# Transformer block: layer norm, normalised sigmoid attention, feed-forward network

A Trainium2 kernel in raw Bass for eight cores, and a series of changes to it. Each change is traced through the code, then its result is given.

The kernel projects K, V and Q from 512-token blocks with weights centred by `fold`, while `stats_tile` computes each token's variance from `xrb`. `att0_block` runs sigmoid attention for query tile 0 on the block just projected; `att_rest` then runs tiles 1 to 3 on K and V chunks streamed through `kring` and `vring`, and `merge` weaves in the projection and feed-forward items. `att_batch` emits its score matmuls and sigmoids first and then the previous batch's value matmuls, kept in `self.pend`. Row sums are gathered by VectorE adds or by matmuls with ones, and the VectorE sums are split into BF16 `rhi` and `rlo` for the tensor engine. The index `hp` counts pairs of heads; the traces call each pair a head. Compute instructions and DMAs go through `emit`, which raises a semaphore per engine or DMA stream and waits only for the tokens its caller lists.

## The inputs

The reference program's inputs, by name, type and shape, before any split over the cores:

~~~text
L0_attn_x: float32 [2, 8192, 1024]
L0_attn_Wq: float32 [1024, 1024]
L0_attn_Wk: float32 [1024, 1024]
L0_attn_Wv: float32 [1024, 1024]
L0_attn_Wo: float32 [1024, 1024]
L0_ffn_w1_w: float32 [4096, 1024]
L0_ffn_w1_s: float32 [4096]
L0_ffn_w2_w: float32 [4096, 1024]
L0_ffn_w2_s: float32 [4096]
L0_ffn_h1_w: float32 [4096, 4096]
L0_ffn_h1_s: float32 [4096]
L0_ffn_h2_w: float32 [4096, 4096]
L0_ffn_h2_s: float32 [4096]
L0_ffn_w3_w: float32 [1024, 4096]
L0_ffn_w3_s: float32 [1024]
~~~

## The kernel

This version passes the check below. Parts that the changes do not touch are left out, as marked.

~~~python
import numpy as np
from contextlib import ExitStack
import concourse.bass as bass
import concourse.mybir as mybir
from concourse.bass_utils import run_bass_kernel_spmd
F32 = mybir.dt.float32
BF16 = mybir.dt.bfloat16
AF = mybir.ActivationFunctionType
ALU = mybir.AluOpType
D, NH, DH, NCD, DHID, NCH = 1024, 16, 64, 8, 4096, 32
S_ALL, T_OWN = 8192, 2048
QT = 512
NQT = T_OWN // QT
BLK = 512
NBLK = S_ALL // BLK
NKC = S_ALL // 128
CK = 1024
NCK = S_ALL // CK
EPS_LN = 1e-5
EPS_ATT = 1e-6
ATT_SCALE = DH ** -0.5
INV_SQRT2 = 0.7071067811865476
WO0, W12_0, H1_0, H2_0, W3_0, NWB = 0, 2, 18, 50, 82, 90
ENGS = ("pe", "act", "dve", "sy", "gp")
class Item:
    def __init__(self, cost, fn, blk=None, last=False):
        self.w, self.fn, self.blk, self.last = cost, fn, blk, last
class Builder:
    def __init__(self):
        self.nc = bass.Bass("TRN2", target_bir_lowering=False)
        self.ctx = ExitStack()
        self.streams = {e: [] for e in ENGS}
        self.sems, self.cnt = {}, {}
        self.waited = {e: {} for e in ENGS}
    def sem(self, name):
        self.sems[name] = self.ctx.enter_context(self.nc.semaphore(name))
        self.cnt[name] = 0
        return name
    def emit(self, eng, fn, waits=(), inc=None, n=1):
        need = {}
        for s, v in waits:
            if v > self.waited[eng].get(s, 0):
                need[s] = max(v, need.get(s, 0))
        self.waited[eng].update(need)
        wl = [(self.sems[s], v) for s, v in need.items()]
        if inc is None:
            inc = eng
        self.cnt[inc] += n
        h = self.sems[inc]
        def closure(e, fn=fn, wl=wl, h=h, n=n):
            for hw, v in wl:
                e.wait_ge(hw, v)
            fn(e).then_inc(h, n)
        self.streams[eng].append(closure)
        return (inc, self.cnt[inc])
    def dma(self, eng, dst, src, sem, waits=()):
        return self.emit(eng, lambda e: e.dma_start(dst, src), waits, inc=sem, n=16)
    def act(self, out, in_, func, waits, **more):
        return self.emit("act", lambda e: e.activation(out, in_, func, **more), waits)
    def now(self, *engs):
        return [(s, self.cnt[s]) for s in engs if self.cnt[s] > 0]
    def put_off(self, ticks, fn):
        if ticks:
            self.steps.append((self.ticks + ticks, fn))
        else:
            fn()
# ... lines 67 to 72 left out
    def place(self, name, cols, dtype, off_kb, parts=128):
        off = int(off_kb * 1024)
        t = self.nc.alloc_sbuf_tensor_at(name, [parts, cols], dtype, offset=self.base + off)
        return t
    def tensors(self):
        nc = self.nc
        def din(n, s):
            return nc.dram_tensor(n, s, F32, kind="ExternalInput").ap()
# ... lines 81 to 88 left out
        self.out = nc.dram_tensor("out", [NQT, NCD, 128, QT], F32, kind="ExternalOutput").ap()
        self.K_sc = nc.dram_tensor("K_sc", [NCD, 128, S_ALL], BF16).ap()
        self.V_sc = nc.dram_tensor("V_sc", [NCD, 128, S_ALL], BF16).ap()
        self.Q_sc = nc.dram_tensor("Q_sc", [NQT, NCD, 128, QT], BF16).ap()
        self.y1_sc = nc.dram_tensor("y1_sc", [NQT, NCD, 128, QT], F32).ap()
        self.slab = self.ctx.enter_context(nc.sbuf_tensor("slab", [128, 207 * 1024], mybir.dt.uint8))
        self.base = nc.sbuf_base - 207 * 1024
        P = self.place
# ... lines 97 to 110 left out
        def sm(name, cols, dtype=F32):
            nonlocal small
            t = P(name, cols, dtype, small)
            small += -(-cols * (4 if dtype == F32 else 2) // 32) * 32 / 1024
            return t
# ... lines 116 to 129 left out
        assert small <= o, small
        b = o
        self.wf = {}
        self.wbf = {n: P(n + "b", NCD * D, BF16, b + 16 * i) for i, n in enumerate(("wq", "wk", "wv"))}
        self.xTb = [P(f"xTb{i}", NCD * BLK, BF16, b + 48 + 8 * i) for i in range(2)]
        self.xrb = [P(f"xrb{i}", D, F32, b + 64 + 4 * i) for i in range(2)]
        self.kblk = [P(f"kblk{i}", NCD * BLK, BF16, b + 72 + 8 * i) for i in range(2)]
        self.vblk = [P(f"vblk{i}", NCD * BLK, BF16, b + 88 + 8 * i) for i in range(2)]
        self.oacc = P("oacc", NCD * QT, F32, b + 104)
        self.rsacc = P("rsacc", NCD // 2 * 1024, F32, b + 120)
        self.rs64 = P("rs64", NCD // 2 * QT, F32, b + 136)
        self.q0 = P("q0", NCD * QT, BF16, b + 152)
        self.qst = [P("qst0", QT, BF16, b + 160), P("qst1", QT, BF16, b + 163)]
        self.Rb = [P("Rb0", QT, F32, b + 161), P("Rb1", QT, F32, 24)]
        self.stgB = P("stgB", NCD * D, F32, b + 88)
        self.stgA = P("stgA", NCD * D, F32, b + 120)
        self.io = [P(f"io{i}", QT, F32, b + 2 * i) for i in range(4)]
        self.y1b = P("y1b", NCD * QT, BF16, b + 8)
        self.ln2 = P("ln2", NCD * QT, BF16, b + 8)
        self.wring = [P(f"wring{i}", 4096, BF16, b + 16 + 8 * i) for i in range(3)]
# ... lines 150 to 155 left out
        self.f = P("f", NCD * QT, BF16, b + 104)
        self.fsq = P("fsq", NCD * QT, BF16, b + 112)
        self.tmp += [P(f"tmp{i}", QT, F32, b + 136 + 2 * (i - 4)) for i in (4, 5)]
        self.y1sq = [P(f"y1sq{i}", QT, BF16, b + (140 + i if i < 4 else 156 + i)) for i in range(NCD)]
        self.vring = [P(f"vring{i}", CK, BF16, b + 144 + 2 * i) for i in range(4)]
        self.lnm = [P(f"lnm{i}", QT, F32, b + 152 + 2 * i) for i in range(2)]
        self.lnr = [P(f"lnr{i}", QT, F32, b + 156 + 2 * i) for i in range(2)]
        self.rsx = P("rsx", QT, F32, b + 154)
        self.xs = [P(f"xs{i}", QT, F32, b + (64 if i < 4 else 136) + 2 * i) for i in range(NCD)]
        self.qst8 = [P(f"qst8_{i}", QT, BF16, 12 + i) for i in range(8)]
        ps = lambda n, c: self.ctx.enter_context(nc.psum_tensor(n, [128, c], F32))
        self.psS = ps("psS", 2048)
        self.psO = ps("psO", 512)
        self.psF = [ps(f"psF{i}", 512) for i in range(3)]
    def semaphores(self):
        names = ["pe", "act", "dve", "gp", "ld_c", "ld_wf0", "ld_wf1", "ld_wf2", "ld_wf3", "ld_wv0", "ld_wv1", "ld_wv2",
                 "ld_wv3", "ld_wq0", "ld_wq1", "ld_wq2", "ld_wq3",
                 "ld_x0", "ld_x1", "ld_r0", "ld_r1", "ld_w0", "ld_w1", "ld_w2",
                 "ld_k0", "ld_k1", "ld_k2", "ld_k3", "ld_v0", "ld_v1", "ld_v2", "ld_v3", "ld_q0", "ld_q1",
# ... lines 175 to 178 left out
    def bank(self):
        i = self.fq.pop(0)
        return i, self.f_free[i]
    def give(self, i, waits):
        self.f_free[i] = list(waits)
        self.fq.append(i)
    def tslot(self):
        i = self.tn % 6
        self.tn += 1
        return i, self.t_free[i]
    def start(self):
        E = self.emit
        self.fq, self.f_free = [0, 1, 2], [[], [], []]
        E("gp", lambda e: e.memset(self.onesb[:], 1.0))
        E("gp", lambda e: e.memset(self.onesf[:], 1.0))
        self.ones_ok = [E("gp", lambda e: e.memset(self.epsl[:], EPS_LN))]
        self.xfree = [[], []]
        self.load_x(0)
        toks = {}
        quarter = [slice(i * 2 * D, (i + 1) * 2 * D) for i in range(4)]
        toks["wk"] = [self.dma("sy", self.stgA[:, sl], self.wqkv["wk"][:, sl], f"ld_wf{i}")
                      for i, sl in enumerate(quarter)]
        self.rfree = [[], []]
        self.xr_tok = {}
        for t in range(2):
            self.load_r(t)
        toks["wv"] = [self.dma("sy", self.stgB[:, sl], self.wqkv["wv"][:, sl], f"ld_wv{i}")
                      for i, sl in enumerate(quarter)]
        for src, dst in ((self.s1, self.s1b), (self.s2, self.s2b), (self.hs1, self.hs1b),
                         (self.hs2, self.hs2b), (self.ident, self.idt)):
            self.dma("sy", dst[:], src, "ld_c")
        self.c_ok = [self.dma("sy", self.s3b[:], self.s3, "ld_c")]
        self.w_ok["wk"] = self.fold(self.stgA, self.wbf["wk"], toks["wk"], 0)
        for t in range(2):
            self.stats_tile(t)
        toks["wq"] = [self.dma("sy", self.stgA[:, sl], self.wqkv["wq"][:, sl], f"ld_wq{i}", self.w_ok["wk"])
                      for i, sl in enumerate(quarter)]
        self.load_x(1, toks["wv"][-1:])
        items = self.proj_items(0)
        for it in items[:6]:
            it.fn()
        for t in range(2, 4):
            self.stats_tile(t)
        self.w_ok["wv"] = self.fold(self.stgB, self.wbf["wv"], toks["wv"], 1)
        self.stats_rows(0, 4)
        for it in items[6:8]:
            it.fn()
        self.vfree = [list(self.w_ok["wv"]), list(self.w_ok["wv"])]
        for i, it in enumerate(items[8:16]):
            it.fn()
            if i == 1:
                for r in items[16:19]:
                    r.fn()
            if i == 3:
                self.w_ok["wq"] = self.fold(self.stgA, self.wbf["wq"], toks["wq"], 0)
        for i, it in enumerate(items[19:]):
            it.fn()
            if i % 2:
                self.stats_tile(4 + i // 2)
        self.stats_rows(4, 8)
        for src, e_, h_ in ((self.hs1b, self.he1, self.hh1), (self.hs2b, self.he2, self.hh2)):
            E("dve", lambda e, s=src, d=e_: e.tensor_scalar_mul(d[:], s[:], INV_SQRT2), self.c_ok)
            E("dve", lambda e, s=src, d=h_: e.tensor_scalar_mul(d[:], s[:], 0.5), self.c_ok)
    def fold(self, stg, dst, toks, slot):
        o = slot * 1024
        for ic in range(NCD):
            sl = slice(ic * D, (ic + 1) * D)
            cv = self.act(dst[:, sl], stg[:, sl], AF.Copy, [toks[ic // 2]])
            for h in range(2):
                last = self.emit("pe", lambda e, ic=ic, h=h: e.matmul(
                    self.psS[:, o + h * 512:o + h * 512 + 512], self.onesb[:],
                    dst[:, ic * D + h * 512: ic * D + h * 512 + 512],
                    start=(ic == 0), stop=(ic == NCD - 1)), [cv] + self.ones_ok + self.s_free[slot])
        toks = []
        for g in range(4):
            sums = bass.AP(self.psS, o + g * 256, [[2048, 128], [0, NCD], [1, 256]])
            cols = lambda t, g=g: bass.AP(t, g * 256, [[NCD * D, 128], [D, NCD], [1, 256]])
            toks.append(self.emit("dve", lambda e, sums=sums, cols=cols: e.scalar_tensor_tensor(
                cols(dst), sums, -1.0 / D, cols(stg), ALU.mult, ALU.add), [last]))
        self.s_free[slot] = [toks[-1]]
        return toks
    def load_x(self, b, waits=()):
        p = b % 2
        src = self.xT[b if b < NBLK else b - NBLK + 2]
        self.xtok[b] = self.dma("gp", self.xTb[p][:], src, f"ld_x{p}", self.xfree[p] + list(waits))
    def load_r(self, t):
        p = t % 2
        self.xr_tok[t] = self.dma("sy", self.xrb[p][:], self.xr[t], f"ld_r{p}", self.rfree[p])
    def stats_tile(self, t):
        p = t % 2
        E = self.emit
        for h in range(2):
            E("dve", lambda e, h=h: e.bn_stats(self.bns[p][:, h * 6:h * 6 + 6],
                                               self.xrb[p][:, h * 512:h * 512 + 512]), [self.xr_tok[t]])
        self.rfree[p] = self.now("dve")
        if t + 2 < NKC:
            self.load_r(t + 2)
        self.var_ok = E("dve", lambda e: e.bn_aggr(self.mva[:, 2 * t:2 * t + 2], self.bns[p][:, 0:12]),
                        self.now("dve"))
    def stats_rows(self, t0, t1):
        var = bass.AP(self.mva, 2 * t0 + 1, [[2 * NKC, 128], [2, t1 - t0]])
        a = self.act(self.rv[:, t0:t1], var, AF.Ln, [self.var_ok] + self.ones_ok, bias=self.epsl[:, 0:1])
        a = self.act(self.rv[:, t0:t1], self.rv[:, t0:t1], AF.Exp, [a], scale=-0.5)
        d = self.emit("dve", lambda e: e.tensor_scalar_mul(self.rk[:, t0:t1], self.rv[:, t0:t1], ATT_SCALE), [a])
        for t in range(t0, t1):
            self.r_ok[t] = [a, d]
    def proj_items(self, pos):
        E = self.emit
# ... lines 287 to 292 left out
            def mm(e):
                for ic in range(NCD):
                    i = e.matmul(self.psF[bk][:], self.wbf["wk"][:, ic * D + oc * 128: ic * D + oc * 128 + 128],
                                 x[:, ic * BLK:(ic + 1) * BLK], start=(ic == 0), stop=(ic == NCD - 1))
                return i
# ... lines 298 to 332 left out
        def r_diag(j):
            tg = b * 4 + j
            i = j % 2
            rst[j] = E("dve", lambda e: e.tensor_scalar_mul(self.dg[i][:], self.idt[:], self.rv[:, tg:tg + 1]),
                       self.c_ok + self.r_ok[tg] + self.dg_free[i])
# ... lines 338 to 343 left out
        def r_a():
            r_diag(0)
            r_diag(1)
# ... lines 347 to 352 left out
        def r_c():
            r_mm(2, [])
            t = r_mm(3, [])
            a = self.act(Rb[:], self.psF[rst["bk"]][:], AF.Copy, [t] + self.rb_free[pos % 2])
            self.give(rst["bk"], [a])
            self.rb_ok[pos % 2] = [a]
        def q_item(oc):
            bk, fw = self.bank()
            def mm(e):
                for ic in range(NCD):
                    i = e.matmul(self.psF[bk][:], self.wbf["wq"][:, ic * D + oc * 128: ic * D + oc * 128 + 128],
                                 x[:, ic * BLK:(ic + 1) * BLK], start=(ic == 0), stop=(ic == NCD - 1))
                return i
            t = E("pe", mm, [self.xtok[pos], self.w_ok["wq"][oc // 2]] + fw)
            if b == 0:
                d = E("dve", lambda e: e.tensor_mul(self.q0[:, oc * QT:(oc + 1) * QT], self.psF[bk][:], Rb[:]),
                      [t] + self.rb_ok[pos % 2])
                self.q0_ok = [d]
            else:
                i = oc % 2 if pos < NBLK else oc
                dst = (self.qst if pos < NBLK else self.qst8)[i]
                d = E("dve", lambda e: e.tensor_mul(dst[:], self.psF[bk][:], Rb[:]),
                      [t] + self.rb_ok[pos % 2] + self.qst_free[i])
                self.qst_free[i] = [self.dma("sy", self.Q_sc[b, oc], dst[:], f"st_q{i}", [d])]
            self.give(bk, [d])
            self.rb_free[pos % 2] = [d]
            if oc == NCD - 1:
                self.q_done = [t]
                self.x_done(pos)
        if pos < NBLK:
            for oc in range(NCD):
                items.append(Item(8, lambda oc=oc: k_item(oc)))
            for tk in range(4):
                for oh in range(2):
                    items.append(Item(8, lambda tk=tk, oh=oh: v_item(tk, oh)))
        if pos < 2 or pos >= NBLK:
            items += [Item(0, r_a), Item(0, r_b), Item(0, r_c)]
            for oc in range(NCD):
                items.append(Item(8, lambda oc=oc: q_item(oc)))
        return items
    def x_done(self, b):
        self.xfree[b % 2] = self.now("pe")
        if b + 2 < NBLK + 2:
            self.load_x(b + 2)
    def att_batch(self, kt, koff, k_w, vt, voff, v_w, q_ap, q_w, kcg, first, last, add, done, evac=None,
                  rs=None):
        E = self.emit
        rs = rs or (first, last)
        w = self.wn % 3
        self.wn += 1
        sig = []
        for j in range(2):
            def mm(e, j=j):
                for h in range(2):
                    i = e.matmul(self.psS[:, j * 1024 + h * 512: j * 1024 + h * 512 + 512],
                                 kt[h * 64:h * 64 + 64, koff + j * 128: koff + j * 128 + 128],
                                 q_ap[h * 64:h * 64 + 64], start=True, stop=True)
                return i
            t = E("pe", mm, k_w + q_w + self.s_free[j])
            a = self.act(self.wtil[w][:, j * 1024:(j + 1) * 1024], self.psS[:, j * 1024:(j + 1) * 1024], AF.Sigmoid,
                         [t] + self.w_free[w] + self.r_ok[kcg + j], scale=self.rk[:, kcg + j:kcg + j + 1])
            self.s_free[j] = [a]
            sig.append(a)
        s_tok = t
        prev, self.pend = self.pend, None
        if prev is not None:
            prev()
        def pv():
            def mm(e):
                for j in range(2):
                    for h in range(2):
                        i = e.matmul(self.psO[h * 64:h * 64 + 64, :],
                                     vt[:, voff + j * 128 + h * 64: voff + j * 128 + h * 64 + 64],
                                     self.wtil[w][:, j * 1024 + h * 512: j * 1024 + h * 512 + 512],
                                     start=(first and j == 0), stop=(last and j == 1))
                    if add is None:
                        for h in range(2):
                            i = e.matmul(self.psF[bk][h * 64:h * 64 + 64, :], self.onesb[:, 0:64],
                                         self.wtil[w][:, j * 1024 + h * 512: j * 1024 + h * 512 + 512],
                                         start=(rs[0] and j == 0), stop=(rs[1] and j == 1))
                return i
            fw = []
            if add is None:
                if rs[0]:
                    self.rs_bank, fw = self.bank()
                bk = self.rs_bank
            t = E("pe", mm, [sig[1]] + v_w + (self.o_free if first else []) + fw)
            if evac is not None:
                evac(t)
            d = None
            if add is not None:
                d = add(self.wtil[w], sig)
            self.w_free[w] = [t] + ([d] if d else [])
            done(t, d)
        self.pend = pv
        return s_tok
    def att_close(self):
        prev, self.pend = self.pend, None
        if prev is not None:
            prev()
    def adds(self, dst, fresh):
        def add(wt, sig):
            E = self.emit
            if fresh:
                return E("dve", lambda e: e.tensor_tensor(dst, wt[:, 0:1024], wt[:, 1024:2048], ALU.add),
                         [sig[1]] + self.acc_w)
            d = E("dve", lambda e: e.tensor_tensor(dst, dst, wt[:, 0:1024], ALU.add), [sig[0]] + self.now("dve"))
            return E("dve", lambda e: e.tensor_tensor(dst, dst, wt[:, 1024:2048], ALU.add), [sig[1], d])
        return add
    def normalise(self, hp, sums, s_w, o_src, o_w, more=None):
        E = self.emit
        st = {}
        def high():
            st["a"] = self.act(self.rhi[:], sums, AF.Copy, s_w + self.rh_free)
        def low():
            st["d"] = E("dve", lambda e: e.tensor_tensor(self.rlo[:], sums, self.rhi[:], ALU.subtract),
                        [st["a"]] + self.rh_free)
            self.acc_w = [st["a"], st["d"]]
        def total():
            bk, fw = self.bank()
            def mm(e):
                for h in range(2):
                    for s, r in enumerate((self.rhi, self.rlo)):
                        i = e.matmul(self.psF[bk][h * 64:h * 64 + 64, :], self.onesb[:, 0:64],
                                     r[:, h * 512:h * 512 + 512], start=(s == 0), stop=(s == 1))
                return i
            t = E("pe", mm, [st["a"], st["d"]] + fw)
            self.rh_free = [t]
            if more is None:
                r = E("dve", lambda e: e.tensor_scalar_add(self.rec[:], self.psF[bk][:], EPS_ATT),
                      [t] + self.rec_free)
            else:
                r = E("dve", lambda e: e.scalar_tensor_tensor(self.rec[:], self.psF[bk][:], EPS_ATT, more,
                                                              ALU.add, ALU.add), [t] + self.rec_free)
            self.give(bk, [r])
            st["r"] = r
        def divide():
            r = E("dve", lambda e: e.reciprocal(self.rec[:], self.rec[:]), [st["r"]])
            r = E("dve", lambda e: e.tensor_mul(self.obuf[:, hp * QT:(hp + 1) * QT], o_src, self.rec[:]),
                  [r] + o_w + self.ob_free)
            self.rec_free = [r]
            self.otmp_free = [r]
            self.ob_ok = [r]
            self.n_norm += 1
        for k, fn in enumerate((high, low, total, divide)):
            self.put_off(k + 1, fn)
    def att0_block(self, b):
        E = self.emit
        p = b % 2
        end = b == NBLK - 1
        for hp in range(NCD):
            on_pe = hp % 2 == 1
            dst = (self.rs64[:, hp // 2 * QT:(hp // 2 + 1) * QT] if on_pe else
                   self.rsacc[:, hp // 2 * 1024:(hp // 2 + 1) * 1024])
            o = self.oacc[:, hp * QT:(hp + 1) * QT]
            def plus(s, ps, t):
                if b == 0:
                    return E("dve", lambda e: e.tensor_copy(s, ps[:]), [t] + self.acc_w)
                return E("dve", lambda e: e.tensor_tensor(s, s, ps[:], ALU.add), [t])
            def evac(t, hp=hp, dst=dst, on_pe=on_pe, o=o, plus=plus):
                if end:
                    finish(t, hp, dst, on_pe, o, plus)
                    return
                self.o_free = [plus(o, self.psO, t)]
                if on_pe:
                    self.give(self.rs_bank, [plus(dst, self.psF[self.rs_bank], t)])
                if hp == NCD - 1:
                    self.vfree[p] = [t, self.v_st[b]]
            def done(t, d, hp=hp):
                if d is not None:
                    self.rs_tok[hp] = [d]
            def finish(t, hp, dst, on_pe, o, plus):
                bk = self.rs_bank
                if not on_pe:
                    def mm(e):
                        for h in range(2):
                            for s, r in enumerate((self.rhi, self.rlo)):
                                i = e.matmul(self.psF[bk][h * 64:h * 64 + 64, :], self.onesb[:, 0:64],
                                             r[:, h * 512:h * 512 + 512], start=False, stop=(s == 1))
# ... lines 532 to 535 left out
                self.o_free = [d]
                if on_pe:
                    r = E("dve", lambda e: e.scalar_tensor_tensor(self.rec[:], self.psF[bk][:], EPS_ATT, dst,
                                                                  ALU.add, ALU.add), [t] + self.rec_free)
                else:
                    r = E("dve", lambda e: e.tensor_scalar_add(self.rec[:], self.psF[bk][:], EPS_ATT),
                          [t2] + self.rec_free)
                self.give(bk, [r])
                r = E("dve", lambda e: e.reciprocal(self.rec[:], self.rec[:]), [r])
                r = E("dve", lambda e: e.tensor_mul(self.obuf[:, hp * QT:(hp + 1) * QT], o, self.rec[:]), [r, d])
                self.rec_free = [r]
                self.ob_ok = [r]
                self.n_norm += 1
            for g in range(2):
                if end and g == 0 and not on_pe:
                    a = self.act(self.rhi[:], dst, AF.Copy, self.rs_tok[hp] + self.rh_free)
                    d = E("dve", lambda e, dst=dst: e.tensor_tensor(self.rlo[:], dst, self.rhi[:], ALU.subtract),
                          [a] + self.rh_free)
                    self.hl_ok = [a, d]
                kc = b * 4 + g * 2
                add = None if on_pe or end else self.adds(dst, b == 0 and g == 0)
                t = self.att_batch(self.kblk[p], hp * BLK + g * 256, self.k_ok[b], self.vblk[p], hp * BLK + g * 256,
                                   self.v_ok[b], self.q0[:, hp * QT:(hp + 1) * QT], self.q0_ok, kc,
                                   g == 0, g == 1, add, done, evac if g == 1 else None,
                                   (g == 0, g == 1 and on_pe) if end else None)
                self.kfree[p] = [t, self.k_st[b]]
                yield
    def chunk_order(self):
        for q in range(1, NQT):
            for hp in range(NCD):
                for ck in range(NCK):
                    yield q, hp, ck
    def load_kv(self, kind):
        n = self.kvn[kind]
        if n >= len(self.chunks):
            return
        self.kvn[kind] += 1
        q, hp, ck = self.chunks[n]
        s = n % 4
        ring, src, free = ((self.kring, self.K_sc, self.kr_free) if kind == "k" else
                           (self.vring, self.V_sc, self.vr_free))
        st = self.k_st if kind == "k" else self.v_st
        b1 = (ck + 1) * CK // BLK - 1
        w = free[s] + [st[b1], st[b1 - 1]]
        self.kv_tok[kind, n] = self.dma("sy", ring[s][:], src[hp, :, ck * CK:(ck + 1) * CK], f"ld_{kind}{s}", w)
    def load_q(self, n):
        if n >= (NQT - 1) * NCD:
            return
        q, hp = 1 + n // NCD, n % NCD
        self.q_tok[n] = self.dma("sy", self.qring[n % 2][:], self.Q_sc[q, hp], f"ld_q{n % 2}",
                                 self.qr_free[n % 2] + sum(self.qst_free, []))
    def att_rest(self, n_pe):
        n = 0
        for c, (q, hp, ck) in enumerate(self.chunks):
            qn = (q - 1) * NCD + hp
            s = c % 4
            acc = self.acc[qn % 2]
            for g in range(4):
                kc = ck * 8 + g * 2
                first, last = kc == 0, kc == NKC - 2
                on_pe, n = n < n_pe, n + 1
                def done(t, d, c=c, s=s, g=g, last=last, hp=hp, acc=acc, qn=qn, close=(n == n_pe)):
                    if close:
                        a = self.act(self.rsx[:], self.psF[self.rs_bank][:], AF.Copy, [t])
                        self.give(self.rs_bank, [a])
                        self.rsx_ok = [a]
                    if g == 3:
                        self.vr_free[s] = [t]
                        self.load_kv("v")
                    if last:
                        a = self.act(self.otmp[:], self.psO[:], AF.Copy, [t] + self.otmp_free)
                        self.o_free = [a]
                        if qn == 0:
                            self.normalise(hp, acc[:], [d] + self.rsx_ok, self.otmp[:], [a], self.rsx[:])
                        else:
                            self.normalise(hp, acc[:], [d], self.otmp[:], [a])
                t = self.att_batch(self.kring[s], g * 256, [self.kv_tok["k", c]], self.vring[s], g * 256,
                                   [self.kv_tok["v", c]], self.qring[qn % 2][:], [self.q_tok[qn]], kc,
                                   first, last, None if on_pe else self.adds(acc[:], first or n == n_pe + 1), done,
                                   None, (first, n == n_pe))
                if g == 3:
                    self.kr_free[s] = [t]
                    self.load_kv("k")
                if last:
                    self.qr_free[qn % 2] = [t]
                    self.load_q(qn + 2)
                yield
    def load_w(self):
        if not self.w_order or not self.w_slots:
            return
        blk = self.w_order.pop(0)
        s = self.w_slots.pop(0)
        t = self.dma("gp", self.wring[s][:], self.wb[blk[1]], f"ld_w{s}", self.wr_free[s])
        self.w_at[blk] = (s, t)
    def w_use(self, blk):
        s, t = self.w_at[blk]
        return self.wring[s], [t]
    def w_done(self, blk):
        s, _ = self.w_at.pop(blk)
        self.wr_free[s] = self.now("pe")
        self.w_slots.append(s)
        self.load_w()
    def ln_items(self, a_of, sq_of, ready, k, lag, load):
        E = self.emit
# ... lines 640 to 643 left out
                def fn(e):
                    for c in range(NCD):
                        i = e.matmul(self.psF[bk][:], self.onesb[:], src(c), start=(c == 0), stop=(c == NCD - 1))
                    return i
# ... lines 648 to 662 left out
            def rstd():
                a = self.act(r[:], r[:], AF.Ln, [st["d"]], bias=self.epsl[:, 0:1])
                a = self.act(r[:], r[:], AF.Exp, [a], scale=-0.5)
                self.ln_ok[k] = [a, st["d"]]
# ... lines 667 to 669 left out
        def all_steps():
            while self.ln_ok[k] is None:
                self.tick()
        self.ln_ready[k] = all_steps
        return [Item(16, sums)]
    def chain_items(self, q):
        E = self.emit
        items = []
        A = lambda c: self.asq[:, c * 1024: c * 1024 + 512]
        SQ = lambda c: self.asq[:, c * 1024 + 512: c * 1024 + 1024]
# ... lines 680 to 683 left out
        def load_all():
            for c in range(NCD):
                xt_of[c] = self.dma("sy", self.xs[c][:], self.xT[q, :, c * QT:(c + 1) * QT],
                                    f"ld_{'kv'[c // 4]}{c % 4}", self.kr_free[c % 4] + self.vr_free[c % 4])
        def load(c):
            if c < NCD and not end:
                i = c % 4
                xt_of[c] = self.dma("sy", self.io[i][:], self.xT[q, :, c * QT:(c + 1) * QT], f"ld_i{i}",
                                    self.io_free[i])
# ... lines 693 to 697 left out
            def mm(e):
                for ic in range(NCD):
                    i = e.matmul(self.psF[bk][:], wt[:, (oc % 4) * 1024 + ic * 128:(oc % 4) * 1024 + ic * 128 + 128],
                                 self.obuf[:, ic * QT:(ic + 1) * QT], start=(ic == 0), stop=(ic == NCD - 1))
                return i
# ... lines 703 to 707 left out
            def out():
                a = self.act(A(oc), self.psF[bk][:], AF.Copy, [t] + self.asq_free)
                a = self.act(SQ(oc), self.psF[bk][:], AF.Square, [t])
                self.give(bk, [a])
                self.a_ok = [a]
# ... lines 713 to 734 left out
            def copies():
                a = self.act(self.y1b[:, c * QT:(c + 1) * QT], y, AF.Copy, [d] + self.w12_pe)
                a = self.act(self.y1sq[c][:], y, AF.Square, [d])
                self.y_ok[c] = [a]
# ... lines 739 to 743 left out
        def all_y():
            while len(self.y_ok) < NCD:
                self.tick()
            return self.y_ok[NCD - 1]
# ... lines 748 to 766 left out
    def w12_items(self, q):
        E = self.emit
# ... lines 769 to 800 left out
    def h_items(self, q, which):
        E = self.emit
# ... lines 803 to 805 left out
        st = {}
        def item(oc, part):
            blk = (q, base + oc)
            wt, ww = self.w_use(blk)
# ... lines 810 to 813 left out
            def mm(e):
                for ic in range(part * 8, part * 8 + 8):
                    i = e.matmul(self.psF[bk][:], wt[:, ic * 128:(ic + 1) * 128], src[:, ic * QT:(ic + 1) * QT],
                                 start=(ic == 0), stop=(ic == NCH - 1))
                return i
# ... lines 819 to 823 left out
            def erf():
                s, sw = self.tslot()
                a = self.act(self.tmp[s][:], self.psF[bk][:], AF.Erf, [t] + sw, scale=he[:, oc:oc + 1])
                hold["s"], hold["a"] = s, a
# ... lines 828 to 847 left out
    def w3_items(self, q):
        E = self.emit
        items = []
        st = {}
        def item(oc, part):
            blk = (q, W3_0 + oc)
            wt, ww = self.w_use(blk)
# ... lines 855 to 858 left out
            def mm(e):
                for ic in range(part * 8, part * 8 + 8):
                    i = e.matmul(self.psF[bk][:], wt[:, ic * 128:(ic + 1) * 128], self.fb1[:, ic * QT:(ic + 1) * QT],
                                 start=(ic == 0), stop=(ic == NCH - 1))
                return i
# ... lines 864 to 881 left out
    def final_items(self, q):
        E = self.emit
        F = lambda c: self.f[:, c * QT:(c + 1) * QT]
        yt_of = {}
        end = q == NQT - 1
        def load(c):
            if c < NCD and not end:
                yt_of[c] = self.dma("sy", self.io[c % 4][:], self.y1_sc[q, c], f"ld_i{c % 4}",
                                    self.io_free[c % 4] + self.y_all[q])
# ... lines 891 to 910 left out
        return items
    def merge(self, items, att, n):
        alike = not any(i.w for i in items)
        total = len(items) if alike else sum(i.w for i in items)
        done = made = 0
        for it in items:
            it.fn()
            done += 1 if alike else it.w
            while made < n * done // total:
                next(att)
                made += 1
            self.tick()
    def build(self):
# ... lines 924 to 926 left out
        self.r_ok = {}
        self.pend, self.steps, self.ticks = None, [], 0
        self.ln_ready = [None, None]
        self.wn = self.tn = self.idn = self.n_norm = 0
        self.s_free, self.w_free, self.o_free = [[], []], [[], [], []], []
        self.t_free = [[] for _ in range(6)]
        self.rh_free = self.rec_free = self.otmp_free = self.ob_free = []
        self.acc_w = []
        self.kfree, self.vfree = [[], []], [[], []]
        self.rb_ok, self.rb_free = [[], []], [[], []]
# ... lines 937 to 940 left out
        self.start()
        self.acc_w = self.w_ok["wv"] + self.w_ok["wq"]
        spans = {b: (2, 4 * b + 8, 4 * b + 16) for b in range(2, 14, 2)}
        spans[1] = (1, 8, 16)
        todo = []
        for b in range(1, NBLK):
            items = self.proj_items(b)
            if b in spans:
                n, t0, t1 = spans[b]
                todo = [list(range(t0, t1))[i::n] for i in range(n)]
                todo = [list(x) for x in np.array_split(np.arange(t0, t1), n)]
                rows = (t0, t1)
            if todo:
                part = todo.pop(0)
                st = [Item(0, lambda t=int(t): self.stats_tile(t)) for t in part]
                if not todo:
                    st.append(Item(0, lambda r=rows: self.stats_rows(*r)))
                out = []
                for i, it in enumerate(items):
                    out.append(it)
                    lo, hi = i * len(st) // len(items), (i + 1) * len(st) // len(items)
                    out += st[lo:hi]
                items = out
            if b == NBLK - 1:
                kept = [self.proj_items(NBLK), self.proj_items(NBLK + 1)]
                for i, its in enumerate(kept):
                    for j in range(3):
                        items.insert(3 + 6 * i + 2 * j, its[j])
            self.merge(items, self.att0_block(b - 1), 16)
            if b == 14:
                self.chunks = list(self.chunk_order())
                self.kvn, self.kv_tok, self.q_tok = {"k": 0, "v": 0}, {}, {}
                self.kr_free = [self.rfree[0] + self.rfree[1] for _ in range(4)]
                self.vr_free = [list(self.w_ok["wq"]) for _ in range(4)]
                self.qr_free = [[], []]
                for _ in range(4):
                    self.load_kv("k")
                    self.load_kv("v")
                self.load_q(0)
                self.load_q(1)
        pd = self.now("pe")
        self.wr_free = [list(pd) for _ in range(3)]
        self.w_slots, self.w_at = [0, 1, 2], {}
        chain = [self.chain_items(q) for q in range(NQT)]
        last = [self.final_items(q) for q in range(NQT)]
        spans = []
        cur = []
        for q in range(NQT):
            cur += self.mix(self.w12_items(q), last[q - 1] if q else [], 2) + self.h_items(q, 1)
            h2, w3 = self.h_items(q, 2), self.w3_items(q)
            if q == NQT - 1:
                cur += h2 + w3 + last[q]
                break
            wo, ln_a, ys, ln_b, ls = self.parts(chain[q + 1])
            cur += h2[:92]
            spans.append(cur)
            for it in h2[100:] + w3[:24]:
                it.w = 3
            cur = h2[92:100] + wo[:4] + h2[100:104] + wo[4:] + h2[104:112] + ln_a
            cur += self.mix(h2[112:], ys, 2) + w3[:3] + ln_b + self.mix(w3[3:22], ls, 2) + w3[22:]
        spans.append(cur)
        order = []
        for it in chain[0] + sum(spans, []):
            if it.blk is not None and it.blk not in order:
                order.append(it.blk)
        self.w_order = order
        for _ in range(3):
            self.load_w()
        self.merge(kept[0][3:] + kept[1][3:], self.att0_block(NBLK - 1), 16)
        n_pe = 22
        att = self.att_rest(n_pe)
        for _ in range(2):
            next(att)
        p0 = self.now("pe", "act", "dve") + [self.k_st[NBLK - 1], self.k_st[NBLK - 2],
                                             self.v_st[NBLK - 1], self.v_st[NBLK - 2]] + sum(self.qst_free, [])
        self.asq_free = list(p0)
        self.t_free = [list(p0) for _ in range(6)]
        self.io_free = [list(p0) for _ in range(4)]
# ... lines 1019 to 1021 left out
        self.y_all, self.fb1_tok, self.fb2_tok = {}, {}, {}
        self.acc_w = list(p0)
        wo, ln_a, ys, ln_b, ls = self.parts(chain[0])
        for part, n in ((wo, 4), (ln_a, 3), (ys, 5), (ln_b, 3), (ls, 5)):
            self.merge(part, att, n)
        per = NKC // 2 * NCD
        for i, part in enumerate(spans):
            self.merge(part, att, per - n_pe if i == 0 else per if i < 3 else 0)
            if i < 3:
                self.put_off(1, self.att_close)
        assert not self.steps
        self.fin = [(s, self.cnt[s]) for s in self.cnt if self.cnt[s] > 0]
    def parts(self, chain):
        return chain[:8], chain[8:9], chain[9:17], chain[17:18], chain[18:]
    def mix(self, main, side, lead):
        out = list(main[:lead])
        n, k = len(main) - lead, 0
        for i, it in enumerate(main[lead:]):
            out.append(it)
            while k < len(side) * (i + 1) // n:
                out.append(side[k])
                k += 1
        return out
    def realize(self):
        fin = [(self.sems[s], v) for s, v in self.fin]
        with self.nc.Block() as blk:
            @blk.tensor
            def _(t):
                for fn in self.streams["pe"]:
                    fn(t)
            @blk.scalar
            def _(s):
                for fn in self.streams["act"]:
                    fn(s)
            @blk.vector
            def _(v):
                for fn in self.streams["dve"]:
                    fn(v)
            @blk.sync
            def _(sy):
                for fn in self.streams["sy"]:
                    fn(sy)
                for h, v in fin:
                    sy.wait_ge(h, v)
            @blk.gpsimd
            def _(g):
                for fn in self.streams["gp"]:
                    fn(g)
        self.ctx.close()
        return self.nc
def build():
    b = Builder()
    b.build()
    return b.realize()
def lay_weights(inputs):
    f32 = lambda n: np.asarray(inputs[n], np.float32)
    def proj(W):
        return np.ascontiguousarray(W.T.reshape(NCD, 128, D).transpose(1, 0, 2).reshape(128, NCD * D))
    def blocks(W, nic, noc):
        return W.T.reshape(nic, 128, noc, 128).transpose(2, 1, 0, 3).reshape(noc, 128, nic * 128)
# ... lines 1082 to 1123 left out
~~~

## The check

Each version is built for the chip and then run in the instruction-level simulator with its race detector on. The run must end, and the outputs must be finite and agree with the reference within bounds. A version can fail by a data race (a PSUM bank conflict among them), a semaphore race, a deadlock, NaN or inf, wrong values, a read of memory that it has not written, or a refusal by the build. The simulator fills memory that was never written with NaN and refuses most reads of bytes that still belong to an earlier tile.

## Change 1, to the kernel above

~~~diff
--- before.py
+++ after.py
@@ -137,7 +137,8 @@
         self.vblk = [P(f"vblk{i}", NCD * BLK, BF16, b + 88 + 8 * i) for i in range(2)]
         self.oacc = P("oacc", NCD * QT, F32, b + 104)
         self.rsacc = P("rsacc", NCD // 2 * 1024, F32, b + 120)
-        self.rs64 = P("rs64", NCD // 2 * QT, F32, b + 136)
+        self.rs64 = P("rs64", NCD // 4 * QT, F32, b + 136)
+        self.rsgp = [P(f"rsgp{i}", 1024, F32, b + 144 + 4 * i) for i in range(2)]
         self.q0 = P("q0", NCD * QT, BF16, b + 152)
         self.qst = [P("qst0", QT, BF16, b + 160), P("qst1", QT, BF16, b + 163)]
         self.Rb = [P("Rb0", QT, F32, b + 161), P("Rb1", QT, F32, 24)]
@@ -450,9 +451,15 @@
         prev, self.pend = self.pend, None
         if prev is not None:
             prev()
-    def adds(self, dst, fresh):
+    def adds(self, dst, fresh, eng="dve"):
         def add(wt, sig):
             E = self.emit
+            if fresh and eng == "gp":
+                return E("gp", lambda e: e.tensor_tensor(dst, wt[:, 0:1024], wt[:, 1024:2048], ALU.add),
+                         [sig[1]] + self.acc_w)
+            if eng == "gp":
+                d = E("gp", lambda e: e.tensor_tensor(dst, dst, wt[:, 0:1024], ALU.add), [sig[0]] + self.now("gp"))
+                return E("gp", lambda e: e.tensor_tensor(dst, dst, wt[:, 1024:2048], ALU.add), [sig[1], d])
             if fresh:
                 return E("dve", lambda e: e.tensor_tensor(dst, wt[:, 0:1024], wt[:, 1024:2048], ALU.add),
                          [sig[1]] + self.acc_w)
@@ -501,9 +508,13 @@
         p = b % 2
         end = b == NBLK - 1
         for hp in range(NCD):
-            on_pe = hp % 2 == 1
-            dst = (self.rs64[:, hp // 2 * QT:(hp // 2 + 1) * QT] if on_pe else
-                   self.rsacc[:, hp // 2 * 1024:(hp // 2 + 1) * 1024])
+            on_pe = hp % 4 == 1
+            if on_pe:
+                dst = self.rs64[:, hp // 4 * QT:(hp // 4 + 1) * QT]
+            elif hp % 2:
+                dst = self.rsgp[hp // 4][:]
+            else:
+                dst = self.rsacc[:, hp // 2 * 1024:(hp // 2 + 1) * 1024]
             o = self.oacc[:, hp * QT:(hp + 1) * QT]
             def plus(s, ps, t):
                 if b == 0:
@@ -552,8 +563,12 @@
                     d = E("dve", lambda e, dst=dst: e.tensor_tensor(self.rlo[:], dst, self.rhi[:], ALU.subtract),
                           [a] + self.rh_free)
                     self.hl_ok = [a, d]
+                    if hp % 2:
+                        for i in range(2):
+                            self.vr_free[hp // 4 * 2 + i] = [a, d]
+                            self.load_kv("v")
                 kc = b * 4 + g * 2
-                add = None if on_pe or end else self.adds(dst, b == 0 and g == 0)
+                add = None if on_pe or end else self.adds(dst, b == 0 and g == 0, "gp" if hp % 2 else "dve")
                 t = self.att_batch(self.kblk[p], hp * BLK + g * 256, self.k_ok[b], self.vblk[p], hp * BLK + g * 256,
                                    self.v_ok[b], self.q0[:, hp * QT:(hp + 1) * QT], self.q0_ok, kc,
                                    g == 0, g == 1, add, done, evac if g == 1 else None,
@@ -975,7 +990,6 @@
                 self.qr_free = [[], []]
                 for _ in range(4):
                     self.load_kv("k")
-                    self.load_kv("v")
                 self.load_q(0)
                 self.load_q(1)
         pd = self.now("pe")
~~~

The change moves the row sums of heads 3 and 7 to GPSIMD in `rsgp`, halves `rs64`, and issues the first `vring` loads inside the last `att0_block`. Two things are to be checked: whether `rhi` and `rlo` still hold a head's own split when its `finish` matmuls read them, and whether each `vring` load waits for the last access to the `rsgp` bytes it covers.

Heads 1 and 5 keep `on_pe`; heads 0, 2, 3, 4, 6 and 7 split, so 2 and 3 are neighbours. The split stands before `att_batch` at g = 0. Head 2's second batch is still `self.pend` there, and `prev()` runs its `finish` only inside that call.

Head 3's Copy of `rsgp0` into `self.rhi` waits for `self.rs_tok[hp]`, a GPSIMD add of block 14, and for `self.rh_free`, which head 2's `finish` has not yet updated. The tokens of head 2's split are in `self.hl_ok` alone. ACT may write `rhi` while DVE still reads it in head 2's subtract, and head 2's matmuls, emitted afterwards, would read head 3's halves. Heads 4 and 7 repeat the pattern.

`rsgp0`, 4 KB at `b + 144`, lies under `vring` slots 0 and 1, and `rsgp1` under 2 and 3. `self.vr_free[hp // 4 * 2 + i] = [a, d]` names the Copy and the subtract, the last reads of those bytes, and `load_kv` waits for both. The loads are ordered; the write to `rhi` is not.

Verdict: it fails with a data race.

Result: the version failed with a data race.

~~~text
RaceCondition: Single-core race (core 0)
WRITE(rhi_48) without proper synchronization with prior op READ(rhi_48) which is DVE instruction #766, but this WRITE is only synchronized with DVE instructions through #764.
Prior Instruction I-35138 : DVE TensorTensor out=[dt.bfloat16@rlo_49_set:[[1024, 128], [1, 1024]]] in=[dt.float32@rsacc_87_set+1024:[[4096, 128], [1, 1024]], dt.bfloat16@rhi_48_set:[[1024, 128], [1, 1024]]] op=AluOpType.subtract  update:S[dve]++1
Current Instruction I-28194 : ACT Activation out=[dt.bfloat16@rhi_48_set:[[1024, 128], [1, 1024]]] in=[dt.float32@rsgp0_89_set:[[1024, 128], [1, 1024]], 0, 1, 0] func=ActivationFunctionType.Copy  update:S[act]++1
~~~

## Change 2, to the kernel above

~~~diff
--- before.py
+++ after.py
@@ -200,42 +200,38 @@
                       for i, sl in enumerate(quarter)]
         self.rfree = [[], []]
         self.xr_tok = {}
+        toks["wv"] = [self.dma("sy", self.stgB[:, sl], self.wqkv["wv"][:, sl], f"ld_wv{i}")
+                      for i, sl in enumerate(quarter)]
         for t in range(2):
             self.load_r(t)
-        toks["wv"] = [self.dma("sy", self.stgB[:, sl], self.wqkv["wv"][:, sl], f"ld_wv{i}")
-                      for i, sl in enumerate(quarter)]
         for src, dst in ((self.s1, self.s1b), (self.s2, self.s2b), (self.hs1, self.hs1b),
                          (self.hs2, self.hs2b), (self.ident, self.idt)):
             self.dma("sy", dst[:], src, "ld_c")
         self.c_ok = [self.dma("sy", self.s3b[:], self.s3, "ld_c")]
         self.w_ok["wk"] = self.fold(self.stgA, self.wbf["wk"], toks["wk"], 0)
-        for t in range(2):
-            self.stats_tile(t)
         toks["wq"] = [self.dma("sy", self.stgA[:, sl], self.wqkv["wq"][:, sl], f"ld_wq{i}", self.w_ok["wk"])
                       for i, sl in enumerate(quarter)]
         self.load_x(1, toks["wv"][-1:])
         items = self.proj_items(0)
-        for it in items[:6]:
+        for it in items[:4]:
             it.fn()
-        for t in range(2, 4):
-            self.stats_tile(t)
         self.w_ok["wv"] = self.fold(self.stgB, self.wbf["wv"], toks["wv"], 1)
+        for i, it in enumerate(items[4:8]):
+            self.stats_tile(i)
+            it.fn()
         self.stats_rows(0, 4)
-        for it in items[6:8]:
-            it.fn()
         self.vfree = [list(self.w_ok["wv"]), list(self.w_ok["wv"])]
         for i, it in enumerate(items[8:16]):
             it.fn()
-            if i == 1:
-                for r in items[16:19]:
-                    r.fn()
+            if i % 2:
+                self.stats_tile(4 + i // 2)
             if i == 3:
                 self.w_ok["wq"] = self.fold(self.stgA, self.wbf["wq"], toks["wq"], 0)
-        for i, it in enumerate(items[19:]):
+        for i, it in enumerate(items[16:]):
             it.fn()
-            if i % 2:
-                self.stats_tile(4 + i // 2)
-        self.stats_rows(4, 8)
+            if i % 2 and i < 8:
+                self.stats_tile(8 + i // 2)
+        self.stats_rows(4, 12)
         for src, e_, h_ in ((self.hs1b, self.he1, self.hh1), (self.hs2b, self.he2, self.hh2)):
             E("dve", lambda e, s=src, d=e_: e.tensor_scalar_mul(d[:], s[:], INV_SQRT2), self.c_ok)
             E("dve", lambda e, s=src, d=h_: e.tensor_scalar_mul(d[:], s[:], 0.5), self.c_ok)
~~~

The change reorders `start`: `wv` loads and folds earlier, the Rb and q items follow the v items, and statistics for tiles 8 to 11 join the prologue. Two things are to be checked: whether `Rb` and the folded `wq` are ready before the q items read them, and whether every `stats_tile` call, including those from `spans` in `build`, finds its own tile in `xrb`.

`fold` for `wq` is emitted at i = 3 of `items[8:16]`, and the q items come later, in `items[16:]`, behind `r_a`, `r_b` and `r_c`. Each `q_item` waits for `self.w_ok["wq"][oc // 2]`, the token of the 256-column group that holds its 128 columns. Its `tensor_mul` waits for `self.rb_ok[pos % 2]`, which `r_c` sets. Both operands are ready.

The prologue calls `stats_tile` for 0 to 3, then `4 + i // 2`, which is 4 to 7, then `8 + i // 2`, which is 8 to 11. Each call issues `self.load_r(t + 2)` into the same half, so `xrb[0]` last receives tile 12, its seventh load, at 7 × 16 = 112 on `ld_r0`.

`spans[1] = (1, 8, 16)` is unchanged, so block 1 calls `stats_tile(8)` again. Its `xr_tok[8]` is the fifth load, 80, and DVE has already waited for tile 10's 96, so no new wait is emitted. `bn_stats` reads `xrb[0]` while tile 12's DMA may still be writing it. Once landed, the bytes would be tile 12's, entered as tile 8's statistics.

Verdict: it fails with a data race.

Result: the version failed with a data race.

~~~text
RaceCondition: Single-core race (core 0)
READ(xrb0_80) without proper synchronization with prior op WRITE(xrb0_80) that updates ld_r0 to 112, but this READ only waited on ld_r0 >= 96. The prior op is SDMA packets on HWDGE queue of SP (qSPDynamicHW) engines 0,1,2,3,4,5,6,7,8,9,10,11,12,13,14,15 (#32 on engine 0).
Prior Instruction I-41629 :  SP DMACopy out=[dt.float32@xrb0_80_set:[[1024, 128], [1, 1024]]] in=[dt.float32@xr_set+1572864:[[1024, 128], [1, 1024]]] queue=qSPDynamicHW mode=Copy oob_is_err=True cce_op=AluOpType.bypass single_packet=False ant_dge_precooked=True  update:S[ld_r0]+=16
Current Instruction I-33790 : DVE BNStats out=[dt.float32@bns0_71_set:[[12, 128], [1, 6]]] in=[dt.float32@xrb0_80_set:[[1024, 128], [1, 512]]]  update:S[dve]++1
~~~

## Change 3, to the kernel above

~~~diff
--- before.py
+++ after.py
@@ -19,6 +19,7 @@
 EPS_LN = 1e-5
 EPS_ATT = 1e-6
 ATT_SCALE = DH ** -0.5
+PE_SUMS = (1, 4, 6)
 INV_SQRT2 = 0.7071067811865476
 WO0, W12_0, H1_0, H2_0, W3_0, NWB = 0, 2, 18, 50, 82, 90
 ENGS = ("pe", "act", "dve", "sy", "gp")
@@ -136,8 +137,8 @@
         self.kblk = [P(f"kblk{i}", NCD * BLK, BF16, b + 72 + 8 * i) for i in range(2)]
         self.vblk = [P(f"vblk{i}", NCD * BLK, BF16, b + 88 + 8 * i) for i in range(2)]
         self.oacc = P("oacc", NCD * QT, F32, b + 104)
-        self.rsacc = P("rsacc", NCD // 2 * 1024, F32, b + 120)
-        self.rs64 = P("rs64", NCD // 2 * QT, F32, b + 136)
+        self.rsacc = P("rsacc", (NCD - len(PE_SUMS)) * 1024, F32, b + 120)
+        self.rs64 = [P(f"rs64_{i}", QT, F32, o) for i, o in enumerate((b + 140, b + 142, 18))]
         self.q0 = P("q0", NCD * QT, BF16, b + 152)
         self.qst = [P("qst0", QT, BF16, b + 160), P("qst1", QT, BF16, b + 163)]
         self.Rb = [P("Rb0", QT, F32, b + 161), P("Rb1", QT, F32, 24)]
@@ -162,7 +163,7 @@
         self.lnr = [P(f"lnr{i}", QT, F32, b + 156 + 2 * i) for i in range(2)]
         self.rsx = P("rsx", QT, F32, b + 154)
         self.xs = [P(f"xs{i}", QT, F32, b + (64 if i < 4 else 136) + 2 * i) for i in range(NCD)]
-        self.qst8 = [P(f"qst8_{i}", QT, BF16, 12 + i) for i in range(8)]
+        self.qst8 = [P(f"qst8_{i}", QT, BF16, 12 + i) for i in range(6)]
         ps = lambda n, c: self.ctx.enter_context(nc.psum_tensor(n, [128, c], F32))
         self.psS = ps("psS", 2048)
         self.psO = ps("psO", 512)
@@ -369,7 +370,7 @@
                       [t] + self.rb_ok[pos % 2])
                 self.q0_ok = [d]
             else:
-                i = oc % 2 if pos < NBLK else oc
+                i = oc % 2 if pos < NBLK else oc % 6
                 dst = (self.qst if pos < NBLK else self.qst8)[i]
                 d = E("dve", lambda e: e.tensor_mul(dst[:], self.psF[bk][:], Rb[:]),
                       [t] + self.rb_ok[pos % 2] + self.qst_free[i])
@@ -501,9 +502,9 @@
         p = b % 2
         end = b == NBLK - 1
         for hp in range(NCD):
-            on_pe = hp % 2 == 1
-            dst = (self.rs64[:, hp // 2 * QT:(hp // 2 + 1) * QT] if on_pe else
-                   self.rsacc[:, hp // 2 * 1024:(hp // 2 + 1) * 1024])
+            on_pe = hp in PE_SUMS
+            n = hp - sum(p < hp for p in PE_SUMS)
+            dst = self.rs64[PE_SUMS.index(hp)][:] if on_pe else self.rsacc[:, n * 1024:(n + 1) * 1024]
             o = self.oacc[:, hp * QT:(hp + 1) * QT]
             def plus(s, ps, t):
                 if b == 0:
@@ -547,7 +548,7 @@
                 self.ob_ok = [r]
                 self.n_norm += 1
             for g in range(2):
-                if end and g == 0 and not on_pe:
+                if end and g == 1 and not on_pe:
                     a = self.act(self.rhi[:], dst, AF.Copy, self.rs_tok[hp] + self.rh_free)
                     d = E("dve", lambda e, dst=dst: e.tensor_tensor(self.rlo[:], dst, self.rhi[:], ALU.subtract),
                           [a] + self.rh_free)
@@ -952,22 +953,17 @@
                 rows = (t0, t1)
             if todo:
                 part = todo.pop(0)
-                st = [Item(0, lambda t=int(t): self.stats_tile(t)) for t in part]
+                st = [Item(1, lambda t=int(t): self.stats_tile(t)) for t in part]
                 if not todo:
-                    st.append(Item(0, lambda r=rows: self.stats_rows(*r)))
+                    st.append(Item(1, lambda r=rows: self.stats_rows(*r)))
                 out = []
                 for i, it in enumerate(items):
                     out.append(it)
                     lo, hi = i * len(st) // len(items), (i + 1) * len(st) // len(items)
                     out += st[lo:hi]
                 items = out
-            if b == NBLK - 1:
-                kept = [self.proj_items(NBLK), self.proj_items(NBLK + 1)]
-                for i, its in enumerate(kept):
-                    for j in range(3):
-                        items.insert(3 + 6 * i + 2 * j, its[j])
             self.merge(items, self.att0_block(b - 1), 16)
-            if b == 14:
+            if b == 12:
                 self.chunks = list(self.chunk_order())
                 self.kvn, self.kv_tok, self.q_tok = {"k": 0, "v": 0}, {}, {}
                 self.kr_free = [self.rfree[0] + self.rfree[1] for _ in range(4)]
@@ -994,8 +990,6 @@
             wo, ln_a, ys, ln_b, ls = self.parts(chain[q + 1])
             cur += h2[:92]
             spans.append(cur)
-            for it in h2[100:] + w3[:24]:
-                it.w = 3
             cur = h2[92:100] + wo[:4] + h2[100:104] + wo[4:] + h2[104:112] + ln_a
             cur += self.mix(h2[112:], ys, 2) + w3[:3] + ln_b + self.mix(w3[3:22], ls, 2) + w3[22:]
         spans.append(cur)
@@ -1006,7 +1000,7 @@
         self.w_order = order
         for _ in range(3):
             self.load_w()
-        self.merge(kept[0][3:] + kept[1][3:], self.att0_block(NBLK - 1), 16)
+        self.merge(self.proj_items(NBLK) + self.proj_items(NBLK + 1), self.att0_block(NBLK - 1), 16)
         n_pe = 22
         att = self.att_rest(n_pe)
         for _ in range(2):
~~~

The change adopts `PE_SUMS` with resized sum buffers, splits into `rhi`/`rlo` at `g == 1`, reweights items, drops `kept`, and starts the `kring`/`vring` prefetch after block 12. Two things are to be checked: whether the first `kring` loads follow every remaining use of `xrb` by `load_r` and `stats_tile`, and whether `finish` reads `rhi` and `rlo` before the next head rewrites them.

For b = 12 `spans` holds (2, 56, 64), and `np.array_split` gives block 12 the tiles 56 to 59 and block 13 the tiles 60 to 63. Each `stats_tile` call of block 12 issues `self.load_r(t + 2)`, so when the `if b == 12:` branch runs, tiles 60 and 61 are already on their way into `xrb[0]` and `xrb[1]`.

The branch sets `self.kr_free` to `self.rfree[0] + self.rfree[1]`, DVE tokens taken after the `bn_stats` of tiles 58 and 59. They imply 30 loads of `xrb[0]`; tile 60 is the 31st. The line that places `kring` is left out, but `self.kr_free` starts from the readers of `xrb`, and `xs` slots 0 to 3, at the offset `b + 64` of `xrb`, wait for `self.kr_free`; so `kring` lies on those bytes. Its first load adds only K store tokens. Both DMAs leave on the SP queue, and the Trainium skill's DMA page says that queue order does not order two writes. Both may write `xrb[0]` at once, and block 13 has still to read it.

The other place holds. At g = 1 head 3's split follows its g = 0 `att_batch`, whose `prev()` emitted head 2's `finish`; its own `finish` comes in head 4's first call. The overlap of `kring` with live `xrb` remains.

Verdict: it fails with a data race.

Result: the version failed with a data race.

~~~text
RaceCondition: Single-core race (core 0)
WRITE(kring0_113) without proper synchronization with prior op WRITE(xrb0_80) that updates ld_r0 to 496, but this WRITE only waited on ld_r0 >= 480. Both are SDMA packets (numbered per (queue, engine) ring, over the whole run, in the order their producers registered them): prior is packets on HWDGE queue of SP (qSPDynamicHW) engines 0,1,2,3,4,5,6,7,8,9,10,11,12,13,14,15 (#111 on engine 0); current is packets on HWDGE queue of SP (qSPDynamicHW) engines 0,1,2,3,4,5,6,7,8,9,10,11,12,13,14,15 (#114 on engine 0): same ring (engine 0), but no packet from #111 up to (not including) #114 carries DMB o [cut]
[cut]
~~~

## Change 4, to the kernel above

~~~diff
--- before.py
+++ after.py
@@ -19,6 +19,7 @@
 EPS_LN = 1e-5
 EPS_ATT = 1e-6
 ATT_SCALE = DH ** -0.5
+PE_SUMS = (1, 4, 6)
 INV_SQRT2 = 0.7071067811865476
 WO0, W12_0, H1_0, H2_0, W3_0, NWB = 0, 2, 18, 50, 82, 90
 ENGS = ("pe", "act", "dve", "sy", "gp")
@@ -136,8 +137,8 @@
         self.kblk = [P(f"kblk{i}", NCD * BLK, BF16, b + 72 + 8 * i) for i in range(2)]
         self.vblk = [P(f"vblk{i}", NCD * BLK, BF16, b + 88 + 8 * i) for i in range(2)]
         self.oacc = P("oacc", NCD * QT, F32, b + 104)
-        self.rsacc = P("rsacc", NCD // 2 * 1024, F32, b + 120)
-        self.rs64 = P("rs64", NCD // 2 * QT, F32, b + 136)
+        self.rsacc = P("rsacc", (NCD - len(PE_SUMS)) * 1024, F32, b + 120)
+        self.rs64 = [P(f"rs64_{i}", QT, F32, o) for i, o in enumerate((b + 140, b + 142, 18))]
         self.q0 = P("q0", NCD * QT, BF16, b + 152)
         self.qst = [P("qst0", QT, BF16, b + 160), P("qst1", QT, BF16, b + 163)]
         self.Rb = [P("Rb0", QT, F32, b + 161), P("Rb1", QT, F32, 24)]
@@ -162,7 +163,7 @@
         self.lnr = [P(f"lnr{i}", QT, F32, b + 156 + 2 * i) for i in range(2)]
         self.rsx = P("rsx", QT, F32, b + 154)
         self.xs = [P(f"xs{i}", QT, F32, b + (64 if i < 4 else 136) + 2 * i) for i in range(NCD)]
-        self.qst8 = [P(f"qst8_{i}", QT, BF16, 12 + i) for i in range(8)]
+        self.qst8 = [P(f"qst8_{i}", QT, BF16, 12 + i) for i in range(6)]
         ps = lambda n, c: self.ctx.enter_context(nc.psum_tensor(n, [128, c], F32))
         self.psS = ps("psS", 2048)
         self.psO = ps("psO", 512)
@@ -369,7 +370,7 @@
                       [t] + self.rb_ok[pos % 2])
                 self.q0_ok = [d]
             else:
-                i = oc % 2 if pos < NBLK else oc
+                i = oc % 2 if pos < NBLK else oc % 6
                 dst = (self.qst if pos < NBLK else self.qst8)[i]
                 d = E("dve", lambda e: e.tensor_mul(dst[:], self.psF[bk][:], Rb[:]),
                       [t] + self.rb_ok[pos % 2] + self.qst_free[i])
@@ -501,9 +502,9 @@
         p = b % 2
         end = b == NBLK - 1
         for hp in range(NCD):
-            on_pe = hp % 2 == 1
-            dst = (self.rs64[:, hp // 2 * QT:(hp // 2 + 1) * QT] if on_pe else
-                   self.rsacc[:, hp // 2 * 1024:(hp // 2 + 1) * 1024])
+            on_pe = hp in PE_SUMS
+            n = hp - sum(p < hp for p in PE_SUMS)
+            dst = self.rs64[PE_SUMS.index(hp)][:] if on_pe else self.rsacc[:, n * 1024:(n + 1) * 1024]
             o = self.oacc[:, hp * QT:(hp + 1) * QT]
             def plus(s, ps, t):
                 if b == 0:
@@ -547,7 +548,7 @@
                 self.ob_ok = [r]
                 self.n_norm += 1
             for g in range(2):
-                if end and g == 0 and not on_pe:
+                if end and g == 1 and not on_pe:
                     a = self.act(self.rhi[:], dst, AF.Copy, self.rs_tok[hp] + self.rh_free)
                     d = E("dve", lambda e, dst=dst: e.tensor_tensor(self.rlo[:], dst, self.rhi[:], ALU.subtract),
                           [a] + self.rh_free)
~~~

The change gives heads 1, 4 and 6 the tensor-engine row sums, resizes `rsacc`, `rs64` and `qst8`, and makes the last block's `rhi`/`rlo` split at `g == 1`. Two things are to be checked: whether each split is emitted after the previous head's `finish` and before its own, and whether the `rs64` tile at offset 18 is clear of other live buffers.

`att_batch` emits its scores and then runs the batch left in `self.pend`. A head's g = 0 call therefore runs the previous head's `finish`, and its own `finish` runs in the next head's g = 0 call, or for head 7 in the first step of `att_rest`. The split now stands before the g = 1 call, between the two. For neighbours 2 and 3, head 2's matmuls are emitted while `self.hl_ok` still holds head 2's tokens. Head 3's Copy and subtract follow and list `self.rh_free`. No printed line fills that list before `att_rest`, so its use in the split points to the lines left out of `finish`, after its matmuls. `dst` is final, since `add` is None in the last block.

Six `qst8` slots of 1 KB from 12 end at 18; `rs64_2` takes 2 KB, 18 to 20, and `Rb1`, the next buffer printed, starts at 24. In the kernel above `qst8` already uses 18 to 20 beside the last `att0_block`, so the buffers which that block uses throughout do not lie there. Slots 0 and 1, used again for oc 6 and 7, wait for `self.qst_free[i]`. `rsacc` ends at `b + 140` and `rs64_1` at `b + 144`, where `vring` begins. `tmp` slots 4 and 5, over the tail of `rsacc`, wait for `p0`, taken after the last `finish`.

Verdict: it passes the check.

Result: the version passed the check.
